# A change to a kernel

A Trainium2 kernel in Tile. Each change is traced through the code before it is run; then its result is given, and at the end why.

## The kernel

This version passes the check below.

~~~python
from contextlib import ExitStack
import concourse.bass as bass
import concourse.tile as tile
from concourse import mybir
from concourse._compat import with_exitstack
from concourse.ap import dram_disjoint_views
from concourse.masks import make_identity, make_upper_triangular
F32 = mybir.dt.float32
I32 = mybir.dt.int32
AF = mybir.ActivationFunctionType
ALU = mybir.AluOpType
AX = mybir.AxisListType
PSUM = bass.MemoryType.PSUM
DRAM = bass.MemoryType.DRAM
P = 128
CH = 512
LN_EPS = 1e-5
NORM_EPS_SQ = 1e-24
LOWEST = -3.0e38
LOG1P = (
    1.0, -0.4999989, 0.33329666, -0.24951167, 0.19661018,
    -0.15263274, 0.105329506, -0.056269526, 0.019487686, -0.0031639994,
)
@with_exitstack
def scan_moe_kernel(
    ctx: ExitStack,
    tc: tile.TileContext,
    x: bass.AP,
    means: bass.AP,
    prompt_wT: bass.AP,
    x_proj_wT: bass.AP,
    dt_wT: bass.AP,
    dt_bias: bass.AP,
    a_logs: bass.AP,
    ds_: bass.AP,
    w_gate: bass.AP,
    w1: bass.AP,
    w3: bass.AP,
    w2: bass.AP,
    out: bass.AP,
):
    nc = tc.nc
    B, L, D = x.shape
    K = means.shape[0]
    NS = prompt_wT.shape[1]
    R = dt_wT.shape[0]
    E, _, H = w1.shape
    J = L // P
    ND = D // P
    NH = H // P
    NCH = L // CH
    JC = CH // P
    XP = R + 2 * NS
    assert K == E == 8 and R == 32 and L % CH == 0 and H == CH
    cst = ctx.enter_context(tc.tile_pool(name="cst", bufs=1))
    tok = ctx.enter_context(tc.tile_pool(name="tok", bufs=6))
    sml = ctx.enter_context(tc.tile_pool(name="sml", bufs=1))
    prep = ctx.enter_context(tc.tile_pool(name="prep", bufs=2))
    scn = ctx.enter_context(tc.tile_pool(name="scn", bufs=2))
    wts = ctx.enter_context(tc.tile_pool(name="wts", bufs=2))
    ffn = ctx.enter_context(tc.tile_pool(name="ffn", bufs=2))
    ps_h = ctx.enter_context(tc.tile_pool(name="ps_h", bufs=2, space=PSUM))
    ps_y = ctx.enter_context(tc.tile_pool(name="ps_y", bufs=2, space=PSUM))
    ps_m = ctx.enter_context(tc.tile_pool(name="ps_m", bufs=2, space=PSUM))
    dram = ctx.enter_context(tc.tile_pool(name="dram", bufs=1, space=DRAM))
    acc = [cst.tile([P, J, D], F32, name=f"acc{b}") for b in range(B)]
    xnT = [cst.tile([P, ND, L], F32, name=f"xnT{b}") for b in range(B)]
    pe = [cst.tile([P, J, E], F32, name=f"pe{b}") for b in range(B)]
    pos = [cst.tile([P, J], I32, name=f"pos{b}") for b in range(B)]
    first = [cst.tile([K, 1], F32, name=f"first{b}") for b in range(B)]
    last = [cst.tile([K, 1], F32, name=f"last{b}") for b in range(B)]
    xs_d = [nc.dram_tensor(f"xs{b}", [L, D], F32, kind="Internal").ap() for b in range(B)]
    ys_d = [dram.tile([L, D], F32, name=f"ys{b}") for b in range(B)]
    bc_d = [
        [dram.tile([2 * NS, CH], F32, name=f"bc{b}_{c}") for c in range(NCH)] for b in range(B)
    ]
    def load_x(b: int):
        rows = x[b].rearrange("(p j) d -> p j d", j=J)
        for j0 in range(0, J, JC):
            nc.sync.dma_start(acc[b][:, j0 : j0 + JC, :], rows[:, j0 : j0 + JC, :])
    load_x(0)
    ident = cst.tile([P, P], F32, name="ident")
    make_identity(nc, ident)
    before = cst.tile([P, P], F32, name="before")
    make_upper_triangular(nc, before, val=1.0, diag=False)
    ones = cst.tile([P, P], F32, name="ones")
    nc.vector.memset(ones, 1.0)
    idx_l = cst.tile([P, J, K], F32, name="idx_l")
    nc.gpsimd.iota(
        idx_l, pattern=[[0, J], [1, K]], base=-K, channel_multiplier=0,
        allow_small_or_imprecise_dtypes=True,
    )
    idx_m = cst.tile([P, K, J], F32, name="idx_m")
    nc.gpsimd.iota(
        idx_m, pattern=[[1, K], [0, J]], base=-K, channel_multiplier=0,
        allow_small_or_imprecise_dtypes=True,
    )
    keep = cst.tile([P, K, J], F32, name="keep")
    nc.vector.memset(keep, 1.0)
    nc.vector.memset(keep[:, :, 0:1], 0.0)
    mrow = scn.tile([K, D], F32, tag="da", name="mrow")
    nc.sync.dma_start(mrow, means)
    rhs16 = cst.tile([P, ND, K + E], F32, name="rhs16")
    nc.sync.dma_start(rhs16[:, :, K:], w_gate.rearrange("(h p) e -> p h e", p=P))
    pwT = cst.tile([P, ND, NS], F32, name="pwT")
    nc.sync.dma_start(pwT, prompt_wT.rearrange("(h p) s -> p h s", p=P))
    xpT = cst.tile([P, ND, XP], F32, name="xpT")
    nc.sync.dma_start(xpT, x_proj_wT.rearrange("(h p) c -> p h c", p=P))
    dtT = cst.tile([R, D], F32, name="dtT")
    nc.sync.dma_start(dtT, dt_wT)
    bias = cst.tile([P, ND], F32, name="bias")
    nc.sync.dma_start(bias, dt_bias)
    dcol = cst.tile([P, ND], F32, name="dcol")
    nc.sync.dma_start(dcol, ds_)
    na = cst.tile([P, ND, NS], F32, name="na")
    nc.sync.dma_start(na, a_logs)
    load_x(1)
    def rsqrt(r, v, shape):
        s = sml.tile(shape, F32, tag="rs_s", name="rs_s")
        nc.scalar.activation(s, v, AF.Sqrt)
        nc.vector.reciprocal(r, s)
        t = sml.tile(shape, F32, tag="rs_t", name="rs_t")
        nc.vector.tensor_mul(t, v, r)
        nc.vector.tensor_mul(t, t, r)
        nc.vector.tensor_scalar(t, t, -0.5, 1.5, ALU.mult, ALU.add)
        nc.vector.tensor_mul(r, r, t)
    msq = cst.tile([K, 1], F32, name="msq")
    mjunk = scn.tile([K, D], F32, tag="hs", name="mjunk")
    nc.scalar.activation(mjunk, mrow, AF.Square, accum_out=msq)
    nc.vector.tensor_scalar_max(msq, msq, NORM_EPS_SQ)
    mr = cst.tile([K, 1], F32, name="mr")
    rsqrt(mr, msq, [K, 1])
    mn = scn.tile([K, D], F32, tag="bu", name="mn")
    nc.vector.tensor_scalar(mn, mrow, mr, None, ALU.mult)
    mT = cst.tile([P, ND, K], F32, name="mT")
    for h in range(ND):
        pt = ps_m.tile([P, 2, K], F32, tag="m", name="pt_m")
        nc.tensor.transpose(pt[:, 0, :], mn[:, h * P : (h + 1) * P], ident[:K, :K])
        nc.tensor.transpose(pt[:, 1, :], mrow[:, h * P : (h + 1) * P], ident[:K, :K])
        nc.vector.tensor_copy(rhs16[:, h, 0:K], pt[:, 0, :])
        nc.vector.tensor_copy(mT[:, h, :], pt[:, 1, :])
    cp = cst.tile([K, XP], F32, name="cp")
    nc.vector.memset(cp, 0.0)
    pc = ps_m.tile([K, NS], F32, tag="m", name="pc")
    for h in range(ND):
        nc.tensor.matmul(pc, lhsT=mT[:, h, :], rhs=pwT[:, h, :], start=h == 0, stop=h == ND - 1)
    nc.vector.tensor_copy(cp[:, R + NS :], pc)
    def over(v, last_dim):
        return v.unsqueeze(2).to_broadcast([P, v.shape[1], last_dim])
    def first_of_max(v, tag):
        m = sml.tile([P, J], F32, tag=f"m{tag}", name="fm_m")
        nc.vector.tensor_reduce(m, v, AX.X, ALU.max)
        c = sml.tile([P, J, K], F32, tag="fm_c", name="fm_c")
        nc.vector.tensor_tensor(c, v, over(m, K), ALU.is_equal)
        nc.vector.tensor_mul(c, c, idx_l)
        i = sml.tile([P, J], F32, tag=f"i{tag}", name="fm_i")
        nc.vector.tensor_reduce(i, c, AX.X, ALU.min)
        return m, i
    def prepare_tokens(b: int):
        nm = sml.tile([P, J], F32, tag="nm", name="nm")
        ve = sml.tile([P, J], F32, tag="ve", name="ve")
        for j0 in range(0, J, JC):
            nj = nm[:, j0 : j0 + JC]
            nc.vector.tensor_reduce(nj, acc[b][:, j0 : j0 + JC, :], AX.X, ALU.add)
            nc.vector.tensor_scalar_mul(nj, nj, -1.0 / D)
            for j in range(j0, j0 + JC):
                junk = scn.tile([P, D], F32, tag="hs", name="junk")
                nc.scalar.activation(
                    junk, acc[b][:, j, :], AF.Square, bias=nm[:, j : j + 1],
                    accum_out=ve[:, j : j + 1],
                )
        nc.vector.tensor_scalar(ve, ve, 1.0 / D, LN_EPS, ALU.mult, ALU.add)
        rstd = sml.tile([P, J], F32, tag="rstd", name="rstd")
        rsqrt(rstd, ve, [P, J])
        ssq = sml.tile([P, J], F32, tag="ssq", name="ssq")
        xns = []
        for j0 in range(0, J, JC):
            xn = tok.tile([P, JC, D], F32, tag="tok", name="xn")
            xns.append(xn)
            for i in range(JC):
                j = j0 + i
                nc.vector.tensor_scalar(
                    xn[:, i, :], acc[b][:, j, :], nm[:, j : j + 1], rstd[:, j : j + 1],
                    ALU.add, ALU.mult,
                )
                junk = scn.tile([P, D], F32, tag="hs", name="junk")
                nc.scalar.activation(junk, xn[:, i, :], AF.Square, accum_out=ssq[:, j : j + 1])
            for h in range(ND):
                pt = ps_m.tile([P, JC, P], F32, tag="m", name="pt_x")
                for i in range(JC):
                    nc.tensor.transpose(pt[:, i, :], xn[:, i, h * P : (h + 1) * P], ident)
                to = xnT[b][:, h, j0 * P : (j0 + JC) * P]
                if h:
                    nc.scalar.copy(to, pt.rearrange("p i t -> p (i t)"))
                else:
                    nc.vector.tensor_copy(to, pt.rearrange("p i t -> p (i t)"))
        psc = ps_m.tile([P, J, K + E], F32, tag="m", name="psc")
        for j in range(J):
            for h in range(ND):
                nc.tensor.matmul(
                    psc[:, j, :], lhsT=xnT[b][:, h, j * P : (j + 1) * P], rhs=rhs16[:, h, :],
                    start=h == 0, stop=h == ND - 1,
                )
        sc = sml.tile([P, J, K], F32, tag="sc", name="sc")
        lg = sml.tile([P, J, E], F32, tag="lg", name="lg")
        nc.vector.tensor_scalar_max(ssq, ssq, NORM_EPS_SQ)
        rn = sml.tile([P, J], F32, tag="rn", name="rn")
        rsqrt(rn, ssq, [P, J])
        nc.vector.tensor_tensor(sc, psc[:, :, 0:K], over(rn, K), ALU.mult)
        nc.vector.tensor_copy(lg, psc[:, :, K:])
        _, bk = first_of_max(sc, "b")
        oh = sml.tile([P, K, J], F32, tag="oh", name="oh")
        nc.vector.tensor_tensor(
            oh, idx_m, bk.unsqueeze(1).to_broadcast([P, K, J]), ALU.is_equal
        )
        cum = sml.tile([P, K, J], F32, tag="cum", name="cum")
        nc.vector.tensor_tensor_scan(
            cum.rearrange("p k j -> p (k j)"), keep.rearrange("p k j -> p (k j)"),
            oh.rearrange("p k j -> p (k j)"), 0.0, ALU.mult, ALU.add,
        )
        tot = sml.tile([P, K], F32, tag="tot", name="tot")
        nc.vector.tensor_copy(tot, cum[:, :, J - 1])
        pn = ps_m.tile([P, 2 * K + 2], F32, tag="m", name="pn")
        nc.tensor.matmul(pn[:, 0:K], lhsT=before, rhs=tot, start=True, stop=True)
        nc.tensor.matmul(pn[:, K : 2 * K], lhsT=ones, rhs=tot, start=True, stop=True)
        nc.tensor.matmul(
            pn[0:K, 2 * K : 2 * K + 1], lhsT=tot, rhs=ones[:, 0:1], start=True, stop=True
        )
        cnt = sml.tile([P, K], F32, tag="cnt", name="cnt")
        nc.vector.tensor_copy(cnt, pn[:, K : 2 * K])
        base = sml.tile([P, K], F32, tag="base", name="base")
        nc.vector.tensor_tensor_scan(base, ones[:, 0:K], cnt, 0.0, ALU.mult, ALU.add)
        nc.vector.tensor_sub(base, base, cnt)
        nc.vector.scalar_tensor_tensor(base, base, -1.0, pn[:, 0:K], ALU.add, ALU.add)
        cntT = sml.tile([K, 1], F32, tag="cntT", name="cntT")
        nc.vector.tensor_copy(cntT, pn[0:K, 2 * K : 2 * K + 1])
        po = ps_m.tile([K, 1], F32, tag="m", name="po")
        nc.tensor.matmul(po, lhsT=before[0:K, 0:K], rhs=cntT, start=True, stop=True)
        nc.vector.tensor_copy(first[b], po)
        nc.vector.tensor_add(last[b], first[b], cntT)
        nc.vector.tensor_tensor(cum, cum, over(base, J), ALU.add)
        nc.vector.tensor_mul(cum, cum, oh)
        posf = sml.tile([P, J], F32, tag="posf", name="posf")
        nc.vector.tensor_reduce(posf, cum.rearrange("p k j -> p j k"), AX.X, ALU.add)
        nc.vector.tensor_copy(pos[b], posf)
        for j, view in enumerate(dram_disjoint_views(xs_d[b], J)):
            nc.gpsimd.indirect_dma_start(
                out=view, out_offset=bass.IndirectOffsetOnAxis(ap=pos[b][:, j : j + 1], axis=0),
                in_=xns[j // JC][:, j % JC, :], in_offset=None,
            )
        m1, i1 = first_of_max(lg, "1")
        oh1 = sml.tile([P, J, E], F32, tag="oh1", name="oh1")
        nc.vector.tensor_tensor(oh1, idx_l, over(i1, E), ALU.is_equal)
        nc.vector.scalar_tensor_tensor(lg, oh1, LOWEST, lg, ALU.mult, ALU.add)
        m2, i2 = first_of_max(lg, "2")
        oh2 = sml.tile([P, J, E], F32, tag="oh2", name="oh2")
        nc.vector.tensor_tensor(oh2, idx_l, over(i2, E), ALU.is_equal)
        nc.vector.tensor_sub(m2, m2, m1)
        e2 = sml.tile([P, J], F32, tag="e2", name="e2")
        nc.scalar.activation(e2, m2, AF.Exp)
        p1 = sml.tile([P, J], F32, tag="p1", name="p1")
        nc.vector.tensor_scalar_add(p1, e2, 1.0)
        nc.vector.reciprocal(p1, p1)
        nc.vector.tensor_mul(e2, e2, p1)
        nc.vector.tensor_tensor(oh1, oh1, over(p1, E), ALU.mult)
        nc.vector.tensor_tensor(oh2, oh2, over(e2, E), ALU.mult)
        nc.vector.tensor_add(pe[b], oh1, oh2)
    for b in range(B):
        prepare_tokens(b)
    nc.scalar.activation(na, na, AF.Exp)
    nc.vector.tensor_scalar_mul(na, na, -1.0)
    def prepare_scan(b: int, c: int):
        xs = tok.tile([P, JC, D], F32, tag="tok", name="xs")
        nc.sync.dma_start(
            xs, xs_d[b][c * CH : (c + 1) * CH, :].rearrange("(i p) d -> p i d", p=P)
        )
        u = prep.tile([P, ND, CH], F32, tag="u", name="u")
        for h in range(ND):
            pt = ps_m.tile([P, JC, P], F32, tag="m", name="pt_u")
            for i in range(JC):
                nc.tensor.transpose(pt[:, i, :], xs[:, i, h * P : (h + 1) * P], ident)
            nc.scalar.copy(u[:, h, :], pt.rearrange("p i t -> p (i t)"))
        at = prep.tile([K, CH], F32, tag="e", name="at", bufs=1)
        nc.gpsimd.iota(
            at, pattern=[[1, CH]], base=c * CH, channel_multiplier=0,
            allow_small_or_imprecise_dtypes=True,
        )
        member = prep.tile([K, CH], F32, tag="r", name="member", bufs=1)
        nc.vector.tensor_scalar(member, at, first[b], None, ALU.is_ge)
        nc.vector.scalar_tensor_tensor(member, at, last[b], member, ALU.is_lt, ALU.mult)
        px = ps_m.tile([XP, CH], F32, tag="m", name="px")
        for h in range(ND):
            nc.tensor.matmul(px, lhsT=xpT[:, h, :], rhs=u[:, h, :], start=h == 0, stop=False)
        nc.tensor.matmul(px, lhsT=cp, rhs=member, start=False, stop=True)
        xd = prep.tile([XP, CH], F32, tag="xd", name="xd")
        nc.scalar.copy(xd, px)
        nc.sync.dma_start(bc_d[b][c], xd[R:XP, :])
        dl = prep.tile([P, ND, CH], F32, tag="dl", name="dl")
        for h in range(ND):
            pd = ps_m.tile([P, CH], F32, tag="m", name="pd")
            nc.tensor.matmul(
                pd, lhsT=dtT[:, h * P : (h + 1) * P], rhs=xd[0:R, :], start=True, stop=True
            )
            e = prep.tile([P, CH], F32, tag="e", name="e", bufs=1)
            nc.scalar.activation(e, pd, AF.Abs, bias=bias[:, h : h + 1])
            nc.scalar.activation(e, e, AF.Exp, scale=-1.0)
            r = prep.tile([P, CH], F32, tag="r", name="r", bufs=1)
            nc.scalar.activation(r, pd, AF.Relu, bias=bias[:, h : h + 1])
            d = dl[:, h, :]
            nc.vector.tensor_scalar(d, e, LOG1P[-1], None, ALU.mult)
            for k in LOG1P[-2::-1]:
                nc.vector.scalar_tensor_tensor(d, d, k, e, ALU.add, ALU.mult)
            nc.vector.tensor_add(d, d, r)
        du = prep.tile([P, ND, CH], F32, tag="du", name="du")
        nc.vector.tensor_mul(du, dl, u)
        for h in range(ND):
            nc.scalar.activation(u[:, h, :], u[:, h, :], AF.Copy, scale=dcol[:, h : h + 1])
        return u, dl, du
    carry = cst.tile([P, NS, ND], F32, name="carry")
    def scan_state(b: int, c: int, n: int, y, dl, du):
        bc = scn.tile([P, 2, CH], F32, tag="bc", name="bc", bufs=3)
        nc.sync.dma_start(
            bc, bc_d[b][c].rearrange("(t n) l -> n t l", t=2)[n].partition_broadcast(P)
        )
        for h in range(ND):
            da = scn.tile([P, CH], F32, tag="da", name="da")
            nc.scalar.activation(da, dl[:, h, :], AF.Exp, scale=na[:, h, n : n + 1])
            bu = scn.tile([P, CH], F32, tag="bu", name="bu")
            nc.vector.tensor_mul(bu, du[:, h, :], bc[:, 0, :])
            hs = scn.tile([P, CH], F32, tag="hs", name="hs")
            start = carry[:, n, h : h + 1] if c else 0.0
            nc.vector.tensor_tensor_scan(hs, da, bu, start, ALU.mult, ALU.add)
            if c < NCH - 1:
                nc.scalar.copy(carry[:, n, h : h + 1], hs[:, CH - 1 : CH])
            hc = scn.tile([P, CH], F32, tag="hc", name="hc")
            nc.gpsimd.tensor_mul(hc, hs, bc[:, 1, :])
            nc.gpsimd.tensor_add(y[:, h, :], y[:, h, :], hc)
    def finish_scan(b: int, c: int, y):
        yt = tok.tile([P, JC, D], F32, tag="tok", name="yt")
        for i0 in range(0, JC, 2):
            pt = ps_m.tile([P, 2, D], F32, tag="m", name="pt_y")
            for i in range(2):
                for h in range(ND):
                    nc.tensor.transpose(
                        pt[:, i, h * P : (h + 1) * P],
                        y[:, h, (i0 + i) * P : (i0 + i + 1) * P], ident,
                    )
            nc.scalar.copy(yt[:, i0 : i0 + 2, :], pt)
        nc.sync.dma_start(
            ys_d[b][c * CH : (c + 1) * CH, :].rearrange("(i p) d -> p i d", p=P), yt
        )
    out_rows = [out[b].rearrange("(p j) d -> p j d", j=J) for b in range(B)]
    def add_scan(b: int, j0: int):
        yg = tok.tile([P, JC, D], F32, tag="tok", name="yg")
        for i in range(JC):
            nc.gpsimd.indirect_dma_start(
                out=yg[:, i, :], out_offset=None, in_=ys_d[b],
                in_offset=bass.IndirectOffsetOnAxis(ap=pos[b][:, j0 + i : j0 + i + 1], axis=0),
            )
        to = acc[b][:, j0 : j0 + JC, :]
        nc.gpsimd.tensor_add(to, to, yg)
    weights = {}
    def load_weights(e: int):
        t1 = wts.tile([P, ND, H], F32, tag="w1", name="w1_sb")
        nc.sync.dma_start(t1, w1[e].rearrange("(h p) f -> p h f", p=P))
        t3 = wts.tile([P, ND, H], F32, tag="w3", name="w3_sb")
        nc.sync.dma_start(t3, w3[e].rearrange("(h p) f -> p h f", p=P))
        t2 = wts.tile([P, NH, D], F32, tag="w2", name="w2_sb")
        nc.sync.dma_start(t2, w2[e].rearrange("(h p) d -> p h d", p=P))
        weights[e] = t1, t3, t2
    def expert_up(e: int, b: int, j0: int):
        t1, t3, _ = weights[e]
        g = ffn.tile([P, NH, CH], F32, tag="g", name="g")
        for f in range(NH):
            p1 = ps_h.tile([P, CH], F32, tag="h1", name="p1_ps")
            p3 = ps_h.tile([P, CH], F32, tag="h3", name="p3_ps")
            for w, p in ((t1, p1), (t3, p3)):
                for h in range(ND):
                    nc.tensor.matmul(
                        p, lhsT=w[:, h, f * P : (f + 1) * P],
                        rhs=xnT[b][:, h, j0 * P : j0 * P + CH], start=h == 0, stop=h == ND - 1,
                    )
            t = ffn.tile([P, CH], F32, tag="t", name="t_sb")
            nc.scalar.activation(t, p1, AF.Tanh, scale=0.5)
            nc.vector.scalar_tensor_tensor(t, t, 1.0, p1, ALU.add, ALU.mult)
            nc.vector.scalar_tensor_tensor(g[:, f, :], t, 0.5, p3, ALU.mult, ALU.mult)
        return g
    def expert_down(e: int, b: int, j0: int, g):
        t2 = weights[e][2]
        for i0 in range(0, JC, 2):
            py = ps_y.tile([P, 2, D], F32, tag="y", name="py")
            for i in range(2):
                for f in range(NH):
                    nc.tensor.matmul(
                        py[:, i, :], lhsT=g[:, f, (i0 + i) * P : (i0 + i + 1) * P],
                        rhs=t2[:, f, :], start=f == 0, stop=f == NH - 1,
                    )
            for i in range(2):
                j = j0 + i0 + i
                nc.vector.scalar_tensor_tensor(
                    acc[b][:, j, :], py[:, i, :], pe[b][:, j, e : e + 1], acc[b][:, j, :],
                    ALU.mult, ALU.add,
                )
    def store(b: int, j0: int):
        nc.sync.dma_start(out_rows[b][:, j0 : j0 + JC, :], acc[b][:, j0 : j0 + JC, :])
    blocks = [(b, j0) for b in range(B) for j0 in range(0, J, JC)]
    units = [(e, b, j0) for e in range(E) for b, j0 in blocks]
    scanned = [False] * B
    expert_done = set()
    pending = []
    def unit_down():
        (e, b, j0), g = pending.pop()
        expert_down(e, b, j0, g)
        if e == E - 1:
            expert_done.add((b, j0))
            if scanned[b]:
                store(b, j0)
    def unit():
        e, b, j0 = units.pop(0)
        if (b, j0) == blocks[0] and e + 1 < E:
            load_weights(e + 1)
        g = expert_up(e, b, j0)
        if pending:
            unit_down()
        pending.append(((e, b, j0), g))
    load_weights(0)
    pieces = [(b, c) for b in range(B) for c in range(NCH)]
    n_slots, n_units, done, slot = len(pieces) * NS, len(units) - 4, 0, 0
    ready = prepare_scan(*pieces[0])
    for k, (b, c) in enumerate(pieces):
        y, dl, du = ready
        for n in range(NS):
            scan_state(b, c, n, y, dl, du)
            slot += 1
            while done * n_slots < slot * n_units:
                unit()
                done += 1
            if n == NS // 2 and k + 1 < len(pieces):
                ready = prepare_scan(*pieces[k + 1])
        finish_scan(b, c, y)
        if c == NCH - 1:
            for j0 in range(0, J, JC):
                add_scan(b, j0)
                if (b, j0) in expert_done:
                    store(b, j0)
            scanned[b] = True
    while units:
        unit()
    unit_down()
def kernel(
    L0_attn_x, L0_attn_means, L0_attn_prompt_weight, L0_attn_x_proj_weight,
    L0_attn_dt_projs_weight, L0_attn_dt_projs_bias, L0_attn_A_logs, L0_attn_Ds,
    L0_ffn_w_gate, L0_ffn_w1, L0_ffn_w3, L0_ffn_w2,
):
    import numpy as np
    import concourse.bacc as bacc
    from concourse.bass_utils import run_bass_kernel_spmd
    def columns(v):
        v = np.asarray(v)
        return v.reshape(-1, P, *v.shape[1:]).swapaxes(0, 1)
    ins = {
        "x": L0_attn_x,
        "means": L0_attn_means,
        "prompt_wT": np.asarray(L0_attn_prompt_weight).T,
        "x_proj_wT": np.asarray(L0_attn_x_proj_weight).T,
        "dt_wT": np.asarray(L0_attn_dt_projs_weight).T,
        "dt_bias": columns(L0_attn_dt_projs_bias),
        "a_logs": columns(L0_attn_A_logs),
        "ds": columns(L0_attn_Ds),
        "w_gate": L0_ffn_w_gate,
        "w1": L0_ffn_w1,
        "w3": L0_ffn_w3,
        "w2": L0_ffn_w2,
    }
    ins = {f"in_{k}_dram": np.ascontiguousarray(v) for k, v in ins.items()}
    nc = bacc.Bacc("TRN2", target_bir_lowering=False, num_devices=1)
    args = [
        nc.dram_tensor(k, v.shape, mybir.dt.from_np(v.dtype), kind="ExternalInput").ap()
        for k, v in ins.items()
    ]
    shape = ins["in_x_dram"].shape
    args.append(nc.dram_tensor("out_0_dram", shape, F32, kind="ExternalOutput").ap())
    with tile.TileContext(nc) as tc:
        scan_moe_kernel(tc, *args)
    r = run_bass_kernel_spmd(nc, [ins], core_ids=[0])
    return r.results[0]["out_0_dram"]
~~~

## The check

Each version is built for the chip and then run in the instruction-level simulator with its race detector on. The run must end, and the outputs must be finite and agree with the reference within bounds. A version can fail by a data race, a semaphore race, a deadlock, NaN or inf, wrong values, a read of memory that it has not written, or a refusal by the build. The simulator fills memory that was never written with NaN and refuses most reads of bytes that still belong to an earlier tile. Tile gives a tile its slot at its first write; tiles of one tag take their slots in the order in which the code first writes them, while other ready work may be reordered; a deadlock over slots is found when the kernel is built. The race detector takes semaphore waits and drains, with what follows from them, as order. Queue order serves between TensorE's matmuls and transposes, except in the row-tile case below; on another engine it does not order a compute instruction's write after an earlier compute instruction's read, whatever the distance. It also counts as data races, when nothing orders them, two engines on one PSUM bank and 32-partition quadrant, reads included; two matmuls from different row tiles of one tiling mode into one bank and quadrant; and two Pool instructions in which different Q7 cores both read or both write the same 16 partitions, the cores being counted from each operand's start partition. A wait on an engine's compute instruction covers its earlier compute instructions. Most reads of SBUF or PSUM bytes last written under another tensor's name are refused, padding included.

## Change 1, to the kernel above

~~~diff
--- before.py
+++ after.py
@@ -34,9 +34,7 @@
     a_logs: bass.AP,
     ds_: bass.AP,
     w_gate: bass.AP,
-    w1: bass.AP,
-    w3: bass.AP,
-    w2: bass.AP,
+    w_all: bass.AP,
     out: bass.AP,
 ):
     nc = tc.nc
@@ -44,13 +42,18 @@
     K = means.shape[0]
     NS = prompt_wT.shape[1]
     R = dt_wT.shape[0]
-    E, _, H = w1.shape
+    E = w_gate.shape[1]
+    H = w_all.shape[2] // (3 * D // P)
     J = L // P
     ND = D // P
     NH = H // P
     NCH = L // CH
     JC = CH // P
     XP = R + 2 * NS
+    TS = 256
+    TI = TS // P
+    NT = (2 * B * L - E) // TS + E
+    BJ = B * J
     assert K == E == 8 and R == 32 and L % CH == 0 and H == CH
     cst = ctx.enter_context(tc.tile_pool(name="cst", bufs=1))
     tok = ctx.enter_context(tc.tile_pool(name="tok", bufs=6))
@@ -64,12 +67,17 @@
     ps_m = ctx.enter_context(tc.tile_pool(name="ps_m", bufs=2, space=PSUM))
     dram = ctx.enter_context(tc.tile_pool(name="dram", bufs=1, space=DRAM))
     acc = [cst.tile([P, J, D], F32, name=f"acc{b}") for b in range(B)]
-    xnT = [cst.tile([P, ND, L], F32, name=f"xnT{b}") for b in range(B)]
-    pe = [cst.tile([P, J, E], F32, name=f"pe{b}") for b in range(B)]
+    xnT = cst.tile([P, ND, L], F32, name="xnT")
+    lg_all = cst.tile([P, BJ, E], F32, name="lg_all")
+    prob = [cst.tile([P, BJ], F32, name=f"prob{k}") for k in range(2)]
+    slot = [cst.tile([P, BJ], I32, name=f"slot{k}") for k in range(2)]
+    tile_e = cst.tile([P, NT], I32, name="tile_e")
     pos = [cst.tile([P, J], I32, name=f"pos{b}") for b in range(B)]
     first = [cst.tile([K, 1], F32, name=f"first{b}") for b in range(B)]
     last = [cst.tile([K, 1], F32, name=f"last{b}") for b in range(B)]
     xs_d = [nc.dram_tensor(f"xs{b}", [L, D], F32, kind="Internal").ap() for b in range(B)]
+    xg_d = nc.dram_tensor("xg", [NT * TS, D], F32, kind="Internal").ap()
+    yg_d = dram.tile([NT * TS, D], F32, name="yg")
     ys_d = [dram.tile([L, D], F32, name=f"ys{b}") for b in range(B)]
     bc_d = [
         [dram.tile([2 * NS, CH], F32, name=f"bc{b}_{c}") for c in range(NCH)] for b in range(B)
@@ -85,9 +93,9 @@
     make_upper_triangular(nc, before, val=1.0, diag=False)
     ones = cst.tile([P, P], F32, name="ones")
     nc.vector.memset(ones, 1.0)
-    idx_l = cst.tile([P, J, K], F32, name="idx_l")
+    idx_l = cst.tile([P, BJ, K], F32, name="idx_l")
     nc.gpsimd.iota(
-        idx_l, pattern=[[0, J], [1, K]], base=-K, channel_multiplier=0,
+        idx_l, pattern=[[0, BJ], [1, K]], base=-K, channel_multiplier=0,
         allow_small_or_imprecise_dtypes=True,
     )
     idx_m = cst.tile([P, K, J], F32, name="idx_m")
@@ -98,6 +106,16 @@
     keep = cst.tile([P, K, J], F32, name="keep")
     nc.vector.memset(keep, 1.0)
     nc.vector.memset(keep[:, :, 0:1], 0.0)
+    keep2 = cst.tile([P, E, BJ], F32, name="keep2")
+    nc.vector.memset(keep2, 1.0)
+    nc.vector.memset(keep2[:, :, 0:1], 0.0)
+    idx_t = cst.tile([P, NT], F32, name="idx_t")
+    nc.gpsimd.iota(
+        idx_t, pattern=[[1, NT]], base=0, channel_multiplier=0,
+        allow_small_or_imprecise_dtypes=True,
+    )
+    zrow = cst.tile([P, D], F32, name="zrow")
+    nc.vector.memset(zrow, 0.0)
     mrow = scn.tile([K, D], F32, tag="da", name="mrow")
     nc.sync.dma_start(mrow, means)
     rhs16 = cst.tile([P, ND, K + E], F32, name="rhs16")
@@ -115,6 +133,8 @@
     na = cst.tile([P, ND, NS], F32, name="na")
     nc.sync.dma_start(na, a_logs)
     load_x(1)
+    slots = xg_d.rearrange("(p r) d -> p r d", p=P)
+    nc.scalar.dma_start(slots, zrow.unsqueeze(1).to_broadcast([P, NT * TS // P, D]))
     def rsqrt(r, v, shape):
         s = sml.tile(shape, F32, tag="rs_s", name="rs_s")
         nc.scalar.activation(s, v, AF.Sqrt)
@@ -148,12 +168,13 @@
     def over(v, last_dim):
         return v.unsqueeze(2).to_broadcast([P, v.shape[1], last_dim])
     def first_of_max(v, tag):
-        m = sml.tile([P, J], F32, tag=f"m{tag}", name="fm_m")
+        n = v.shape[1]
+        m = sml.tile([P, n], F32, tag=f"m{tag}", name="fm_m")
         nc.vector.tensor_reduce(m, v, AX.X, ALU.max)
-        c = sml.tile([P, J, K], F32, tag="fm_c", name="fm_c")
+        c = sml.tile([P, n, K], F32, tag="fm_c", name="fm_c")
         nc.vector.tensor_tensor(c, v, over(m, K), ALU.is_equal)
-        nc.vector.tensor_mul(c, c, idx_l)
-        i = sml.tile([P, J], F32, tag=f"i{tag}", name="fm_i")
+        nc.vector.tensor_mul(c, c, idx_l[:, 0:n, :])
+        i = sml.tile([P, n], F32, tag=f"i{tag}", name="fm_i")
         nc.vector.tensor_reduce(i, c, AX.X, ALU.min)
         return m, i
     def prepare_tokens(b: int):
@@ -189,7 +210,7 @@
                 pt = ps_m.tile([P, JC, P], F32, tag="m", name="pt_x")
                 for i in range(JC):
                     nc.tensor.transpose(pt[:, i, :], xn[:, i, h * P : (h + 1) * P], ident)
-                to = xnT[b][:, h, j0 * P : (j0 + JC) * P]
+                to = xnT[:, h, j0 * P : (j0 + JC) * P]
                 if h:
                     nc.scalar.copy(to, pt.rearrange("p i t -> p (i t)"))
                 else:
@@ -198,16 +219,15 @@
         for j in range(J):
             for h in range(ND):
                 nc.tensor.matmul(
-                    psc[:, j, :], lhsT=xnT[b][:, h, j * P : (j + 1) * P], rhs=rhs16[:, h, :],
+                    psc[:, j, :], lhsT=xnT[:, h, j * P : (j + 1) * P], rhs=rhs16[:, h, :],
                     start=h == 0, stop=h == ND - 1,
                 )
         sc = sml.tile([P, J, K], F32, tag="sc", name="sc")
-        lg = sml.tile([P, J, E], F32, tag="lg", name="lg")
         nc.vector.tensor_scalar_max(ssq, ssq, NORM_EPS_SQ)
         rn = sml.tile([P, J], F32, tag="rn", name="rn")
         rsqrt(rn, ssq, [P, J])
         nc.vector.tensor_tensor(sc, psc[:, :, 0:K], over(rn, K), ALU.mult)
-        nc.vector.tensor_copy(lg, psc[:, :, K:])
+        nc.vector.tensor_copy(lg_all[:, b * J : (b + 1) * J, :], psc[:, :, K:])
         _, bk = first_of_max(sc, "b")
         oh = sml.tile([P, K, J], F32, tag="oh", name="oh")
         nc.vector.tensor_tensor(
@@ -248,25 +268,73 @@
                 out=view, out_offset=bass.IndirectOffsetOnAxis(ap=pos[b][:, j : j + 1], axis=0),
                 in_=xns[j // JC][:, j % JC, :], in_offset=None,
             )
+        return xns
+    def route(xns):
+        lg = lg_all
         m1, i1 = first_of_max(lg, "1")
-        oh1 = sml.tile([P, J, E], F32, tag="oh1", name="oh1")
+        oh1 = sml.tile([P, BJ, E], F32, tag="oh1", name="oh1")
         nc.vector.tensor_tensor(oh1, idx_l, over(i1, E), ALU.is_equal)
         nc.vector.scalar_tensor_tensor(lg, oh1, LOWEST, lg, ALU.mult, ALU.add)
         m2, i2 = first_of_max(lg, "2")
-        oh2 = sml.tile([P, J, E], F32, tag="oh2", name="oh2")
+        oh2 = sml.tile([P, BJ, E], F32, tag="oh2", name="oh2")
         nc.vector.tensor_tensor(oh2, idx_l, over(i2, E), ALU.is_equal)
+        both = sml.tile([P, E, BJ], F32, tag="both", name="both")
+        nc.vector.tensor_add(both.rearrange("p e j -> p j e"), oh1, oh2)
+        cum = sml.tile([P, E, BJ], F32, tag="cum2", name="cum2")
+        nc.vector.tensor_tensor_scan(
+            cum.rearrange("p e j -> p (e j)"), keep2.rearrange("p e j -> p (e j)"),
+            both.rearrange("p e j -> p (e j)"), 0.0, ALU.mult, ALU.add,
+        )
+        tot = sml.tile([P, E], F32, tag="tot2", name="tot2")
+        nc.vector.tensor_copy(tot, cum[:, :, BJ - 1])
+        pn = ps_m.tile([P, 2 * E], F32, tag="m", name="pn2")
+        nc.tensor.matmul(pn[:, 0:E], lhsT=before, rhs=tot, start=True, stop=True)
+        nc.tensor.matmul(pn[:, E:], lhsT=ones, rhs=tot, start=True, stop=True)
+        n_i = sml.tile([P, E], I32, tag="n_i", name="n_i")
+        nc.vector.tensor_scalar(n_i, pn[:, E:], float(TS - 1), None, ALU.add)
+        nc.vector.tensor_scalar(
+            n_i, n_i, TS.bit_length() - 1, None, ALU.logical_shift_right
+        )
+        nt = sml.tile([P, E], F32, tag="nt", name="nt")
+        nc.vector.tensor_copy(nt, n_i)
+        end = sml.tile([P, E], F32, tag="end", name="end")
+        nc.vector.tensor_tensor_scan(end, ones[:, 0:E], nt, 0.0, ALU.mult, ALU.add)
+        base = sml.tile([P, E], F32, tag="base2", name="base2")
+        nc.vector.tensor_sub(base, end, nt)
+        nc.vector.tensor_scalar(base, base, float(TS), -1.0, ALU.mult, ALU.add)
+        nc.vector.tensor_add(base, base, pn[:, 0:E])
+        nc.vector.tensor_tensor(cum, cum, over(base, BJ), ALU.add)
+        for oh, s in ((oh1, slot[0]), (oh2, slot[1])):
+            at = sml.tile([P, BJ, E], F32, tag="at", name="at_slot")
+            nc.vector.tensor_mul(at, oh, cum.rearrange("p e j -> p j e"))
+            sf = sml.tile([P, BJ], F32, tag="sf", name="sf")
+            nc.vector.tensor_reduce(sf, at, AX.X, ALU.add)
+            nc.vector.tensor_copy(s, sf)
+        views = dram_disjoint_views(xg_d, 2 * BJ)
+        for b in range(B):
+            for j in range(J):
+                for k in range(2):
+                    n = b * J + j
+                    nc.gpsimd.indirect_dma_start(
+                        out=views[2 * n + k],
+                        out_offset=bass.IndirectOffsetOnAxis(ap=slot[k][:, n : n + 1], axis=0),
+                        in_=xns[b][j // JC][:, j % JC, :], in_offset=None,
+                    )
+        ge = sml.tile([P, NT, E], F32, tag="ge", name="ge")
+        nc.vector.tensor_tensor(
+            ge, over(idx_t, E), end.unsqueeze(1).to_broadcast([P, NT, E]), ALU.is_ge
+        )
+        te = sml.tile([P, NT], F32, tag="te", name="te")
+        nc.vector.tensor_reduce(te, ge, AX.X, ALU.add)
+        nc.vector.tensor_scalar_min(te, te, float(E - 1))
+        nc.vector.tensor_copy(tile_e, te)
         nc.vector.tensor_sub(m2, m2, m1)
-        e2 = sml.tile([P, J], F32, tag="e2", name="e2")
-        nc.scalar.activation(e2, m2, AF.Exp)
-        p1 = sml.tile([P, J], F32, tag="p1", name="p1")
-        nc.vector.tensor_scalar_add(p1, e2, 1.0)
-        nc.vector.reciprocal(p1, p1)
-        nc.vector.tensor_mul(e2, e2, p1)
-        nc.vector.tensor_tensor(oh1, oh1, over(p1, E), ALU.mult)
-        nc.vector.tensor_tensor(oh2, oh2, over(e2, E), ALU.mult)
-        nc.vector.tensor_add(pe[b], oh1, oh2)
-    for b in range(B):
-        prepare_tokens(b)
+        nc.scalar.activation(prob[1], m2, AF.Exp)
+        nc.vector.tensor_scalar_add(prob[0], prob[1], 1.0)
+        nc.vector.reciprocal(prob[0], prob[0])
+        nc.vector.tensor_mul(prob[1], prob[1], prob[0])
+    xns = [prepare_tokens(b) for b in range(B)]
+    route(xns)
     nc.scalar.activation(na, na, AF.Exp)
     nc.vector.tensor_scalar_mul(na, na, -1.0)
     def prepare_scan(b: int, c: int):
@@ -359,94 +427,113 @@
             )
         to = acc[b][:, j0 : j0 + JC, :]
         nc.gpsimd.tensor_add(to, to, yg)
-    weights = {}
-    def load_weights(e: int):
-        t1 = wts.tile([P, ND, H], F32, tag="w1", name="w1_sb")
-        nc.sync.dma_start(t1, w1[e].rearrange("(h p) f -> p h f", p=P))
-        t3 = wts.tile([P, ND, H], F32, tag="w3", name="w3_sb")
-        nc.sync.dma_start(t3, w3[e].rearrange("(h p) f -> p h f", p=P))
-        t2 = wts.tile([P, NH, D], F32, tag="w2", name="w2_sb")
-        nc.sync.dma_start(t2, w2[e].rearrange("(h p) d -> p h d", p=P))
-        weights[e] = t1, t3, t2
-    def expert_up(e: int, b: int, j0: int):
-        t1, t3, _ = weights[e]
-        g = ffn.tile([P, NH, CH], F32, tag="g", name="g")
-        for f in range(NH):
-            p1 = ps_h.tile([P, CH], F32, tag="h1", name="p1_ps")
-            p3 = ps_h.tile([P, CH], F32, tag="h3", name="p3_ps")
-            for w, p in ((t1, p1), (t3, p3)):
-                for h in range(ND):
-                    nc.tensor.matmul(
-                        p, lhsT=w[:, h, f * P : (f + 1) * P],
-                        rhs=xnT[b][:, h, j0 * P : j0 * P + CH], start=h == 0, stop=h == ND - 1,
-                    )
-            t = ffn.tile([P, CH], F32, tag="t", name="t_sb")
+    def load_tile(t: int):
+        e = nc.sync.value_load(tile_e[0:1, t : t + 1], min_val=0, max_val=E - 1)
+        w = wts.tile([P, 3 * ND * H], F32, tag="w", name="w_sb")
+        nc.sync.dma_start(w, w_all[bass.ds(e, 1), :, :].rearrange("e p c -> p (e c)"))
+        xg = ffn.tile([P, TI, D], F32, tag="xg", name="xg_sb")
+        nc.sync.dma_start(
+            xg, xg_d[t * TS : (t + 1) * TS, :].rearrange("(i p) d -> p i d", p=P)
+        )
+        return w, xg
+    def tile_up(w, xg):
+        pt = ps_m.tile([P, ND, TI, P], F32, tag="m", name="pt_g")
+        for h in range(ND):
+            for i in range(TI):
+                nc.tensor.transpose(pt[:, h, i, :], xg[:, i, h * P : (h + 1) * P], ident)
+        xT = ffn.tile([P, ND, TS], F32, tag="xT", name="xT")
+        nc.scalar.copy(xT, pt.rearrange("p h i t -> p h (i t)"))
+        w1, w3 = (
+            w[:, k * ND * H : (k + 1) * ND * H].rearrange("p (h f) -> p h f", h=ND)
+            for k in range(2)
+        )
+        g = ffn.tile([P, NH, TS], F32, tag="g", name="g")
+        for f0 in range(0, NH, 2):
+            p1 = ps_h.tile([P, 2, TS], F32, tag="h1", name="p1_ps")
+            p3 = ps_h.tile([P, 2, TS], F32, tag="h3", name="p3_ps")
+            for wk, p in ((w1, p1), (w3, p3)):
+                for f in range(2):
+                    for h in range(ND):
+                        nc.tensor.matmul(
+                            p[:, f, :], lhsT=wk[:, h, (f0 + f) * P : (f0 + f + 1) * P],
+                            rhs=xT[:, h, :], start=h == 0, stop=h == ND - 1,
+                        )
+            t = ffn.tile([P, 2, TS], F32, tag="t", name="t_sb")
             nc.scalar.activation(t, p1, AF.Tanh, scale=0.5)
             nc.vector.scalar_tensor_tensor(t, t, 1.0, p1, ALU.add, ALU.mult)
-            nc.vector.scalar_tensor_tensor(g[:, f, :], t, 0.5, p3, ALU.mult, ALU.mult)
+            nc.vector.scalar_tensor_tensor(g[:, f0 : f0 + 2, :], t, 0.5, p3, ALU.mult, ALU.mult)
         return g
-    def expert_down(e: int, b: int, j0: int, g):
-        t2 = weights[e][2]
-        for i0 in range(0, JC, 2):
-            py = ps_y.tile([P, 2, D], F32, tag="y", name="py")
-            for i in range(2):
-                for f in range(NH):
-                    nc.tensor.matmul(
-                        py[:, i, :], lhsT=g[:, f, (i0 + i) * P : (i0 + i + 1) * P],
-                        rhs=t2[:, f, :], start=f == 0, stop=f == NH - 1,
-                    )
-            for i in range(2):
-                j = j0 + i0 + i
+    def tile_down(t: int, w, g):
+        w2 = w[:, 2 * ND * H :].rearrange("p (f d) -> p f d", f=NH)
+        py = ps_y.tile([P, TI, D], F32, tag="y", name="py")
+        for i in range(TI):
+            for f in range(NH):
+                nc.tensor.matmul(
+                    py[:, i, :], lhsT=g[:, f, i * P : (i + 1) * P], rhs=w2[:, f, :],
+                    start=f == 0, stop=f == NH - 1,
+                )
+        yo = ffn.tile([P, TI, D], F32, tag="yo", name="yo")
+        nc.scalar.copy(yo, py)
+        nc.sync.dma_start(
+            yg_d[t * TS : (t + 1) * TS, :].rearrange("(i p) d -> p i d", p=P), yo
+        )
+    def add_experts(b: int, j0: int):
+        for k in range(2):
+            yg = tok.tile([P, JC, D], F32, tag="tok", name="ye")
+            for i in range(JC):
+                n = b * J + j0 + i
+                nc.gpsimd.indirect_dma_start(
+                    out=yg[:, i, :], out_offset=None, in_=yg_d,
+                    in_offset=bass.IndirectOffsetOnAxis(ap=slot[k][:, n : n + 1], axis=0),
+                )
+                to = acc[b][:, j0 + i, :]
                 nc.vector.scalar_tensor_tensor(
-                    acc[b][:, j, :], py[:, i, :], pe[b][:, j, e : e + 1], acc[b][:, j, :],
-                    ALU.mult, ALU.add,
+                    to, yg[:, i, :], prob[k][:, n : n + 1], to, ALU.mult, ALU.add
                 )
     def store(b: int, j0: int):
         nc.sync.dma_start(out_rows[b][:, j0 : j0 + JC, :], acc[b][:, j0 : j0 + JC, :])
     blocks = [(b, j0) for b in range(B) for j0 in range(0, J, JC)]
-    units = [(e, b, j0) for e in range(E) for b, j0 in blocks]
-    scanned = [False] * B
-    expert_done = set()
+    loaded = [load_tile(0), load_tile(1)]
     pending = []
-    def unit_down():
-        (e, b, j0), g = pending.pop()
-        expert_down(e, b, j0, g)
-        if e == E - 1:
-            expert_done.add((b, j0))
-            if scanned[b]:
-                store(b, j0)
-    def unit():
-        e, b, j0 = units.pop(0)
-        if (b, j0) == blocks[0] and e + 1 < E:
-            load_weights(e + 1)
-        g = expert_up(e, b, j0)
+    def unit(t: int):
+        if t < NT:
+            g = tile_up(*loaded[t])
         if pending:
-            unit_down()
-        pending.append(((e, b, j0), g))
-    load_weights(0)
+            p, gp = pending.pop()
+            tile_down(p, loaded[p][0], gp)
+            if p + 2 < NT:
+                loaded.append(load_tile(p + 2))
+        if t < NT:
+            pending.append((t, g))
     pieces = [(b, c) for b in range(B) for c in range(NCH)]
-    n_slots, n_units, done, slot = len(pieces) * NS, len(units) - 4, 0, 0
+    last_slot, step, done, added = len(pieces) * NS * 3 // 4, 0, 0, 0
     ready = prepare_scan(*pieces[0])
     for k, (b, c) in enumerate(pieces):
         y, dl, du = ready
         for n in range(NS):
             scan_state(b, c, n, y, dl, du)
-            slot += 1
-            while done * n_slots < slot * n_units:
-                unit()
+            step += 1
+            while done <= NT and done * last_slot < step * (NT + 1):
+                unit(done)
                 done += 1
+            if done > NT and n % 4 == 3 and added < len(blocks):
+                add_experts(*blocks[added])
+                added += 1
             if n == NS // 2 and k + 1 < len(pieces):
                 ready = prepare_scan(*pieces[k + 1])
         finish_scan(b, c, y)
         if c == NCH - 1:
             for j0 in range(0, J, JC):
                 add_scan(b, j0)
-                if (b, j0) in expert_done:
+                if b == B - 1:
                     store(b, j0)
-            scanned[b] = True
-    while units:
-        unit()
-    unit_down()
+        if (b, c) == (B - 1, NCH - 2):
+            while added < len(blocks):
+                add_experts(*blocks[added])
+                added += 1
+            for bb, j0 in blocks:
+                if bb < B - 1:
+                    store(bb, j0)
 def kernel(
     L0_attn_x, L0_attn_means, L0_attn_prompt_weight, L0_attn_x_proj_weight,
     L0_attn_dt_projs_weight, L0_attn_dt_projs_bias, L0_attn_A_logs, L0_attn_Ds,
@@ -458,6 +545,9 @@
     def columns(v):
         v = np.asarray(v)
         return v.reshape(-1, P, *v.shape[1:]).swapaxes(0, 1)
+    def rows(w):
+        w = np.asarray(w)
+        return w.reshape(w.shape[0], -1, P, w.shape[2]).swapaxes(1, 2).reshape(w.shape[0], P, -1)
     ins = {
         "x": L0_attn_x,
         "means": L0_attn_means,
@@ -468,9 +558,7 @@
         "a_logs": columns(L0_attn_A_logs),
         "ds": columns(L0_attn_Ds),
         "w_gate": L0_ffn_w_gate,
-        "w1": L0_ffn_w1,
-        "w3": L0_ffn_w3,
-        "w2": L0_ffn_w2,
+        "w_all": np.concatenate([rows(L0_ffn_w1), rows(L0_ffn_w3), rows(L0_ffn_w2)], axis=2),
     }
     ins = {f"in_{k}_dram": np.ascontiguousarray(v) for k, v in ins.items()}
     nc = bacc.Bacc("TRN2", target_bir_lowering=False, num_devices=1)
~~~

### Trace

1. The diff in order.
- Arguments: `w1, w3, w2` become `w_all`; `H = w_all.shape[2] // (3 * D // P)`; new TS=256, TI=2, NT, BJ.
- Constants: one `xnT` for both batches; `lg_all`, `prob`, `slot`, `tile_e`; DRAM `xg_d` (raw) and `yg_d` (pool).
- Index tiles: `idx_l` grows to BJ; `keep2`, `idx_t`, `zrow` are new; `xg_d` is zero-filled on the ACT queue.
- `first_of_max` takes its length from `v`.
- `prepare_tokens` writes `lg_all` and returns `xns`; `route(xns)` runs after all batches, finds slots and scatters every xn tile to `xg_d`. The tag involved is "tok", 6 slots.
- The expert loop becomes `load_tile`, `tile_up`, `tile_down`, `add_experts`; tags w, xg, xT, g, t, yo, tok, and PSUM m, h1, h3, y.
- The schedule and stores are new; the host builds `w_all`.

2. Sizes. `load_x(0)` and `load_x(1)` give B=2. `pt_y` is [P,2,D] in one bank, so D ≤ 256; `rows` and the ND loops fit D=256, ND=2. H=512, NH=4. `w_all.shape[2]` = 3·2·512 = 3072, and 3072 // (3·256//128 = 6) = 512. Closed by the `H == CH` assert. L is not printed; it decides J and NCH and is taken up in step 9.

3. PSUM. h1 and h3 with 2 buffers take 4 banks, y 2, m 2: 8 in all. `pt_g` [P,2,2,128] fp32 is 2048 B, `p1` [P,2,256] 2048 B, `py` [P,2,256] 2048 B. Each is one bank. Does a second start in the bank spoil the first group? `p[:, 0, :]` finishes h=0,1 before `p[:, 1, :]` starts, so only finished columns lose their bits, and the Trainium skill's PSUM page says that clearing touches bits and not data. Closed by the loop order. `pn2` holds two single-matmul groups at disjoint columns, also closed.

4. Operands. `n_i` is written as I32 from PSUM plus 255, then shifted by TS.bit_length()-1 = 8. For a count of 300: 555>>8 = 2; for 0: 255>>8 = 0. The PSUM side is a read, and only one tensor input of each instruction is in PSUM. `base = (end-nt)*256 - 1 + before-count`; the scan `cum` is at least 1 for the chosen expert, so the first slot is 0. In `route`, `idx_l` runs -8..-1, `over(i1, E)` matches the chosen value, and `LOWEST` masks it. With the second mask over both choices, `both` counts each token twice in different experts, so slots do not repeat.

5. Tile count. The worst sum of ceilings is (2BL-E)//256 + E, which is NT. `te` counts experts with `end <= t`, and `tensor_scalar_min` clamps it to 7, within `max_val=E - 1`. Are unused rows read unwritten? The zero fill covers NT·256 rows as [128, NT·2, 256]; scattered rows overwrite it later. The scatter views and base belong to one DRAM tensor `xg_d`, written and read under that name. `yg_d` is written for all t from 0 to NT-1 by `tile_down`.

6. Weight slots. `loaded` starts with tiles 0 and 1 in 2 "w" slots. At unit(1), `tile_up(1)` is followed by `tile_down(0)` and only then `load_tile(2)`, which takes tile 0's slot after its last reader. Middle: unit(10) runs down(9) and loads 11. Last: unit(NT) runs down(NT-1), `p + 2 < NT` false. "g" needs two live tiles and has two. Closed.

7. `xnT` shared by batches: prepare_tokens(1) overwrites columns read by batch 0's `psc` matmuls. This is a write after read in one tile; the dependency is tracked, and batch 0's matmuls do not need anything from batch 1. Closed.

8. "tok" slots. In `prepare_tokens(b)`, `xn = tok.tile(...)` is allocated once per `for j0 in range(0, J, JC)`, so NCH tiles per batch. Before, their last reader was the scatter to `xs_d[b]` in the same call, needing batch b alone. Now `in_=xns[b][j // JC][:, j % JC, :]` in `route` also reads them, so every xn tile of both batches lives until `route` scatters it. 2·NCH tiles are live against `bufs=6`.
 With NCH=2 that is 4 of 6 slots. With NCH=4 it is 8. Follow NCH=4: batch 0 takes slots 0-3, batch 1's j0=0 and 4 take slots 4 and 5, and j0=8 makes the seventh tile. Its first write, `tensor_scalar(xn[:, i, :], ...)`, needs one of the six slots. Each is freed only after `route`'s scatter of its tile. The scatter's offsets `slot[k]` come from `cum`, which needs `tot` and `lg_all` over all BJ columns, including batch 1, copied from a `psc` that reads `xnT` columns transposed from the seventh and eighth xn tiles. The cycle closes: seventh write → scatter → `slot` → `lg_all` → `psc` → seventh write. No reordering breaks it.

9. Which NCH? Per-partition sums of the passing kernel at L=2048 (J=16), NS about 16: `acc` 32 KiB, `xnT` 32, tok 24, prep 32 (u, dl, du 24, xd 4, e and r 4), scn 28, wts 24, ffn 20, sml and small constants about 10. That is near 202 of the roughly 208 KiB usable. At L=4096 `acc` and `xnT` add 64 KiB and do not fit. At L=1024 about 32 KiB would lie idle, which sits badly with `bufs=1` on "e" and "r", and with `mrow`, `mjunk` and `junk` borrowing scan tags. In the new schedule, NCH=4 and NS=16 give 128 steps, last_slot 96, NT=39; the 40 units end at step 95, and `n % 4 == 3` spreads adds over piece 6 = (B-1, NCH-2). At NCH=2 the same rule would fire only once, at step 48. Both signs point to L=2048, but this is inference, as the line giving L is absent.

10. Space after the change at L=2048: `xnT` loses 16 KiB; ffn becomes (2+2+4+2+2)·2 = 24 KiB (+4); `lg_all`, `keep2`, `zrow` and the `idx_l` growth add about 4; sml grows about 7. The total stays below the earlier one, so no space refusal.

11. Later places. `add_experts` runs only after `done > NT`, or after piece (1, NCH-2), when the units have all run. Batch 0's stores follow its `add_scan` and its expert adds. Batch 1's stores follow `add_scan(1, j0)`. `ye` tiles in "tok" are consumed in order. Nothing fails here.

12. Weighing. The arithmetic, PSUM, weight slots and tail close. The one fault is the lifetime extension of `xns`: eight live tiles in six slots at L=2048, a cycle certain on every schedule and met when the kernel is built. If L were 1024, four tiles would fit and nothing else found would stop the version. The forecast is a slot deadlock.

Verdict before the run: it deadlocks (chance of passing: 25 in 100).

### Result

The version deadlocked.

~~~text
DeadlockException: Deadlock detected!
Tile xn_580 (needed by I-581, InstTensorScalarPtr from kernel.py::203) is waiting for a slot of tag 'tok' of pool 'tok' (bufs=6); all of that tag's slots are held by xn_249, xn_274, xn_299, xn_324, xn_530, xn_555.
If the tiles on a line above must be live at the same time, raise bufs= for their tag or give some of them another tag.
  line 571, in kernel: with tile.TileContext(nc) as tc:
~~~

## Trying a fix

Step 8 found this. `xn_249` to `xn_324` are batch 0's four tiles, `xn_530` and `xn_555` batch 1's first two; `xn_580`, the seventh, waits at I-581. Two more places must come from elsewhere: step 9's total leaves little room for `bufs=8`, while prep's u and dl slots are idle.

~~~diff
--- before.py
+++ after.py
@@ -197,5 +197,6 @@
         xns = []
         for j0 in range(0, J, JC):
-            xn = tok.tile([P, JC, D], F32, tag="tok", name="xn")
+            pool, tag = (prep, ("u", "dl")[j0 // JC % 2]) if b else (tok, "tok")
+            xn = pool.tile([P, JC, D], F32, tag=tag, name="xn")
             xns.append(xn)
             for i in range(JC):
~~~

Batch 0 keeps four of six tok slots; batch 1 takes two u and two dl slots. At D=256 and CH=512 both shapes need 4 KiB, so no space is added. The first scan tiles wait for the scatters of `route`, which need nothing from the scan, so no cycle closes. The remaining risk is a fault hidden behind the build stop: the zero fill against the scattered views, the runtime weight index, or the integer shift. Chance of passing: 76 in 100.

The patched version passed the check.

The run confirms that batch 1's tiles in u and dl end the slot cycle, with space enough and no hidden fault that the check sees; it was not run on a chip. It does not test whether `bufs=8` would fit. The patch cures the fault. It adds an order: the first u and dl writes of `prepare_scan` wait for `route`'s scatters of batch 1. The "w" slots, unused before `load_tile(0)`, could also take spare tiles.

## Why change 1 failed

By the check's text, a tile gets its slot at its first write. The slot comes free only after its tile's last use, here its last reader. So a waiting tile must not feed the last readers of all the tiles that hold its tag's slots. Before the change the last reader of each `xn` tile was the `xs_d[b]` scatter in the same call, which needs that batch alone; four tiles fitted in six slots.

On a chip. The build stops while the instructions are being ordered, so no program exists and nothing reaches a chip.

The trace in hindsight. The forecast was right. Step 8 decided it, down to the seventh tile being batch 1's j0=8. Step 9 is false in "the 40 units end at step 95": the last unit has done=39, and 39·96 = 3744 is first below step·40 at step 94 (3760). Its "spreads adds over piece 6" is incomplete: the first add comes at step 96, the last of piece 5; piece 6 gets four in its loop and the remaining three after `finish_scan`. Step 9 inferred L, which is not printed; the four batch 0 holders, with a gap before the next two, confirm NCH=4 and settle step 12's doubt about L=1024. The patched version's pass bears out that the arithmetic, PSUM, weight slots and tail hold under the check.

To carry over. When a new consumer placed after a loop reads tiles made in every trip, count all trips' tiles against that tag's `bufs`, and check whether the consumer's own operands depend on the tile that is waiting.
